# A change to a kernel

A Trainium2 kernel in raw Bass. Each change is traced through the code before it is run; then its result is given, and at the end why.

## The inputs

From the reference program:

~~~python
kernel_name = 'mk_prb_d1_jaxref_r8_e60e9e'
~~~

The reference program's inputs, by name, type and shape:

~~~text
L0_attn_x: float32 [4, 512, 256]
L0_attn_Wq: float32 [2048, 256]
L0_attn_Wk: float32 [2048, 256]
L0_attn_Wv: float32 [2048, 256]
L0_attn_Wa: float32 [2048, 256]
L0_attn_ba: float32 [2048]
L0_attn_Wb: float32 [16, 256]
L0_attn_bb: float32 [16]
L0_attn_conv_q_w: float32 [2048, 1, 4]
L0_attn_conv_q_b: float32 [2048]
L0_attn_conv_k_w: float32 [2048, 1, 4]
L0_attn_conv_k_b: float32 [2048]
L0_attn_conv_v_w: float32 [2048, 1, 4]
L0_attn_conv_v_b: float32 [2048]
L0_attn_Wg: float32 [2048, 256]
L0_attn_ln_g: float32 [128]
L0_attn_ln_b: float32 [128]
L0_attn_Wo: float32 [256, 2048]
L0_ffn_W_router: float32 [256, 8]
L0_ffn_W_gate: float32 [256, 688]
L0_ffn_W_up: float32 [256, 688]
L0_ffn_W_down: float32 [688, 256]
L0_ffn_sA_gate: float32 [256, 8]
L0_ffn_sB_gate: float32 [8, 688]
L0_ffn_sA_up: float32 [256, 8]
L0_ffn_sB_up: float32 [8, 688]
L0_ffn_sA_down: float32 [688, 8]
L0_ffn_sB_down: float32 [8, 256]
L0_ffn_A_gate: float32 [8, 256, 8]
L0_ffn_B_gate: float32 [8, 8, 688]
L0_ffn_A_up: float32 [8, 256, 8]
L0_ffn_B_up: float32 [8, 8, 688]
L0_ffn_A_down: float32 [8, 688, 8]
L0_ffn_B_down: float32 [8, 8, 256]
L0_ffn_expert_bias: float32 [8]
~~~

## The kernel

This version passes the check below. Parts that the changes do not touch are left out, as marked.

~~~python
from contextlib import ExitStack
import concourse.bass as bass
from concourse import mybir
F32 = mybir.dt.float32
ALU = mybir.AluOpType
ACT = mybir.ActivationFunctionType
AX = mybir.AxisListType
B, T, D, H, DH = 4, 512, 256, 16, 128
NP = B * H
NT = B * T
KC = 4
E, R, DFF = 8, 8, 688
C = 16
BL = 4
NB = C // BL
NSUP = T // C
HALO = (KC - 1) * B
NI = 2 * C
LR = E * R + R
NF = (DFF + 127) // 128
FW = (DFF + NF - 1) // NF
FT = [min(FW, DFF - FW * f) for f in range(NF)]
NX = NT // 128
CH = 512
NCH = NT // CH
OFF = [0, 7, 12, 15]
K_SCALE = float(DH) ** -0.5
HALF = NP // 2
PC = 256
NPC = NT // PC
PT_ = PC // B
PSC = PT_ // C
OSC = CH // B // C
# ... lines 34 to 40 left out
NSMALL = WR0 + 2 * E
PIECES = []
# ... lines 43 to 46 left out
NPIECE = [len(x) for x in PIECES]
NXP = 4
NWK = 2 * sum(NPIECE) + 2 * NXP
WK0 = [2 * sum(NPIECE[:m]) for m in range(NB)]
NR = 16
SLOTS = [list(range(0, 5)), list(range(5, 10)), list(range(10, 14)), list(range(14, 18))]
ADD_AT = [[(0, 0), (1, 0), (1, 1), (2, 1), (3, 2)], [(0, 1), (1, 1), (2, 0), (2, 1), (3, 2)],
          [(0, 1), (1, 1), (2, 1), (3, 2)], [(0, 1), (1, 1), (2, 1), (3, 2)]]
NQ = 3 * H // 4
JOBS, FIRST, EXTRA = [], [], []
# ... lines 57 to 62 left out
NJ = len(JOBS)
WSLOT = {"q": 0, "k": 1, "v": 2, "a": 3}
TAPS = KC - 1
def build(nc, x_tm, wqT, wkT, wvT, waT, wgT, woT, small, w_gate, w_up, w_down, a_gate, b_gate,
          a_up, b_up, a_down, b_down, out):
    def dram(name, shape):
        return nc.dram_tensor(name, shape, F32, kind="Internal").ap()
# ... lines 70 to 72 left out
    bv_d = dram("bv_d", (NSUP, 128, C * NP))
    a_d = dram("a_d", (NSUP, 128, C * NP))
    o_d = dram("o_d", (NSUP, 128, C * NP))
    with ExitStack() as ctx:
        def sb(name, shape):
            return ctx.enter_context(nc.sbuf_tensor(name, shape, F32))
        def sem(name):
            return ctx.enter_context(nc.semaphore(name))
        XNT = sb("XNT", [128, 2, HALO + NT])
        SM = sb("SM", [128, NSMALL])
        ident = sb("ident", [128, 128])
        ones = sb("ones", [128, 128])
        maskG = sb("maskG", [128, HALF])
        maskKT = sb("maskKT", [128, 2])
        mask8 = sb("mask8", [128, 8])
        mask4 = sb("mask4", [128, 4])
        eps = sb("eps", [128, 1])
        NARENA = 48256
        arena = sb("arena", [128, NARENA])
        CW = SM[:, CW0:CW0 + 3 * KC * H].rearrange("p (x i h) -> p x i h", x=3, i=KC)
        CB = SM[:, CB0:CB0 + 3 * H].rearrange("p (x h) -> p x h", x=3)
        BA = SM[:, BA0:BA0 + H]
        BB = SM[:, BB0:BB0 + H]
        LNG, LNB = SM[:, LN0:LN0 + 1], SM[:, LN0 + 1:LN0 + 2]
        WB = SM[:, WB0:WB0 + 2 * H].rearrange("p (c h) -> p c h", c=2)
        EB = SM[:, EB0:EB0 + E]
        WR = SM[:, WR0:WR0 + 2 * E].rearrange("p (c e) -> p c e", c=2)
        pos = [0]
        def take(n):
            pos[0] += n
            assert pos[0] <= NARENA
            return arena[:, pos[0] - n:pos[0]]
        W4 = take(4 * 2 * H * DH).rearrange("p (x c n) -> p x c n", x=4, c=2)
        after_w4 = pos[0]
        KQST = take(PSC * NI * NP)
        KRST = take(PSC * C * NP)
        BVST = take(PSC * C * NP)
        AST = take(PSC * C * NP)
        BETA = take(PSC * C * NP)
        PRE = take(2 * 4 * (HALO + PC)).rearrange("p (s h n) -> p s h n", s=2, h=4)
        ACC = take(3 * 4 * PC).rearrange("p (s h n) -> p s h n", s=3, h=4)
        SIG = take(2 * 4 * PC).rearrange("p (s h n) -> p s h n", s=2, h=4)
        def by_head(tile, h, nh=1, te=1, e=0):
            v = tile.rearrange("p (t e g b h) -> p e g h t b", e=te, g=2, b=B, h=8)[:, e, h // 8]
            return v[:, h % 8:h % 8 + nh]
        pos[0] = 0
        S = take(NP * DH).rearrange("v (p k) -> v p k", p=NP)
        Sr = S.rearrange("v (u a r e) k -> v u r a e k", u=4, a=2, r=4)
        Xf = [take(NI * NP)]
        PTZ = take(4 * 8 * DH).rearrange("r (g s v) -> r g s v", g=4, s=8)
        KTBf = [take(2048)]
        assert pos[0] <= after_w4
        KQf = [take(NI * NP) for _ in range(2)]
        KRf = [take(C * NP) for _ in range(2)]
        BVf = [take(C * NP)]
        Af = [take(C * NP)]
        assert pos[0] <= after_w4 + PSC * NI * NP
        BVf.append(take(C * NP))
        Af.append(take(C * NP))
        assert pos[0] <= after_w4 + PSC * (NI + C) * NP
        STR = take(2 * 4 * DH).rearrange("k (s a e v) -> k s a e v", s=2, a=2, e=2)
        Xf.append(take(NI * NP))
        KTBf.insert(0, take(2048))
        X = [x.rearrange("v (i p) -> v i p", p=NP) for x in Xf]
        KTB = [x.rearrange("r (s e k) -> r s e k", s=8, e=2) for x in KTBf]
        KQ = [x.rearrange("k (i p) -> k i p", p=NP) for x in KQf]
        KR = [x.rearrange("k (a t p) -> k a t p", a=2, p=HALF) for x in KRf]
        BV = [x.rearrange("v (t p) -> v t p", p=NP) for x in BVf]
        A = [x.rearrange("v (t p) -> v t p", p=NP) for x in Af]
        W = take(C * NP).rearrange("v (a t p) -> v a t p", a=2, p=HALF)
        PR = take(16 * NP).rearrange("k (i p) -> k i p", p=NP)
        GBD = take(2 * 24 * HALF).rearrange("r (a i p) -> r a i p", a=2, i=24)
        G2 = take(8 * NI * 8).rearrange("r (s i p) -> r s i p", s=8, p=8)
        PPf = take(C * NP)
        PP = PPf.rearrange("v (p t) -> v p t", t=C)
        WHT = PPf[:, 0:256]
        TT = PPf[:, 256:256 + 7 * NP].rearrange("v (a i p) -> v a i p", a=2, i=7)
        KP = take(C * NP).rearrange("k (p t) -> k p t", t=C)
        PTf = take(8 * DH)
        PT = PTf.rearrange("r (s v) -> r s v", s=8)
        OT = take(C * NP)
        SFX = [take(NB * 3 * NP).rearrange("v (m j p) -> v m j p", m=NB, j=3) for _ in range(2)]
        ABL = [take(NB * NP).rearrange("v (m p) -> v m p", m=NB) for _ in range(2)]
        ASF = [take(NB * NP).rearrange("v (m p) -> v m p", m=NB) for _ in range(2)]
        ACH = [take(NP) for _ in range(2)]
        WGT = take(2 * H * DH).rearrange("p (c n) -> p c n", c=2)
        wgt_at = pos[0] - 2 * H * DH
        pos[0] = 0
        WO = take(H * D).rearrange("p (h d) -> p h d", h=H)
        OC = take(OSC * C * NP)
        GATE = take(H * CH).rearrange("p (h n) -> p h n", h=H)
        BASEC = take(4 * D).rearrange("p (q d) -> p q d", q=4)
        SQO = take(2 * CH).rearrange("p (s n) -> p s n", s=2)
        STD = take(2 * CH).rearrange("p (s n) -> p s n", s=2)
        RSTD = take(2 * CH).rearrange("p (s n) -> p s n", s=2)
        NRM = take(2 * CH).rearrange("p (s n) -> p s n", s=2)
        AFF = take(2 * CH).rearrange("p (s n) -> p s n", s=2)
        Z = take(2 * CH).rearrange("p (s n) -> p s n", s=2)
        YT = take(2 * CH).rearrange("p (c n) -> p c n", c=2)
# ... lines 172 to 174 left out
        XIN = take(NX * D).rearrange("p (n d) -> p n d", n=NX)
        XNf = take(NX * D)
        XN = XNf.rearrange("p (n d) -> p n d", n=NX)
        GT = XNf[:, 0:NX * 64].rearrange("p (n a b) -> p n a b", n=NX, a=E)
        EQ = XNf[:, 1024:1024 + NX * 64].rearrange("p (n a b) -> p n a b", n=NX, a=E)
        WEXP = XNf[:, 2048:2048 + NX * LR].rearrange("p (n l) -> p n l", n=NX)
        HID = XNf[:, 0:NF * CH].rearrange("p (f t) -> p f t", f=NF)
        WG = take(2 * DFF).rearrange("p (c f) -> p c f", c=2)
        WU = take(2 * DFF).rearrange("p (c f) -> p c f", c=2)
        WD = take(NF * D).rearrange("p (f d) -> p f d", f=NF)
        BG = take(DFF)
        BU = take(DFF)
        AD = take(NF * LR).rearrange("p (f l) -> p f l", f=NF)
        AG = take(2 * LR).rearrange("p (c l) -> p c l", c=2)
        AU = take(2 * LR).rearrange("p (c l) -> p c l", c=2)
        BD = take(D)
        WT = take(NT)
        XAG = take(CH)
        XAU = take(CH)
        SG = take(2 * CH).rearrange("p (s t) -> p s t", s=2)
        SQ = SG.rearrange("p s t -> p (s t)")
        HAD = take(CH)
        BASE = take(2 * D).rearrange("p (s d) -> p s d", s=2)
        ST8 = take(8 * NX).rearrange("p (k n) -> p k n", k=8)
        SC = take(NX * E).rearrange("p (n e) -> p n e", n=NX)
        BI = take(NX * E).rearrange("p (n e) -> p n e", n=NX)
        RK = take(NX * E).rearrange("p (n e) -> p n e", n=NX)
        tri = take(E * E).rearrange("p (e f) -> p e f", e=E)
        PS = ctx.enter_context(nc.psum_tensor("PS", [128, 8 * 512], F32))
        def bank(i, n=512, k=1):
            return PS[:, 512 * i:512 * i + n * k]
        ld_x = [sem(f"ld_x{c}") for c in range(4)]
        ld_small, ld_ffn, ld_attn = sem("ld_small"), sem("ld_ffn"), sem("ld_attn")
        consts, masks = sem("consts"), sem("masks")
        ln_step, ln_var, ln_std, xn_ready = sem("ln_step"), sem("ln_var"), sem("ln_std"), sem("xn_ready")
        xnT_psum, xnT_ready = sem("xnT_psum"), sem("xnT_ready")
# ... lines 211 to 216 left out
        base_stored = [sem(f"base_stored{i}") for i in range(2)]
        job_full, job_free = sem("job_full"), sem("job_free")
        tap_add, sig_ready, silu_done = sem("tap_add"), sem("sig_ready"), sem("silu_done")
        k_scaled, v_silu, kr_staged = sem("k_scaled"), sem("v_silu"), sem("kr_staged")
        kq_stored, kr_stored, bv_stored, a_stored = sem("kq_stored"), sem("kr_stored"), sem("bv_stored"), sem("a_stored")
        in_ready = [sem(f"in_ready{i}") for i in range(2)]
        zeros, sfx = sem("zeros"), sem("suffix_products")
        up_psum, s_updated, s_scaled = sem("up_psum"), sem("s_updated"), sem("s_scaled")
        st_psum, st_ready, ro_psum, x_ready = sem("st_psum"), sem("st_ready"), sem("ro_psum"), sem("x_ready")
        prod_ready, bcast_psum = sem("prod_ready"), sem("bcast_psum")
        wk_full, wk_free = sem("work_full"), sem("work_free")
        w_ready, x_decayed, wg_ready, x_step = sem("w_ready"), sem("x_decayed"), sem("wg_ready"), sem("x_step")
        what_ready, x_blk = sem("what_ready"), sem("x_block_decayed")
        wht_psum, wht_ready = sem("wht_psum"), sem("wht_ready")
        kp_ready, kt_psum, kt_ready = sem("kp_ready"), sem("kt_psum"), sem("kt_ready")
        p_ready, pt_psum, pt_ready, ptz_ready = sem("p_ready"), sem("pt_psum"), sem("pt_ready"), sem("ptz_ready")
        o_ready, o_stored = sem("o_ready"), sem("o_stored")
        ld_last, ld_wo, oc_in, centre_ready = sem("ld_last"), sem("ld_wo"), sem("oc_in"), sem("centre_ready")
        gate_psum, gate_raw, gate_ready, base_in = sem("gate_psum"), sem("gate_raw"), sem("gate_ready"), sem("base_in")
        cen_psum, squared, var_psum, std = sem("cen_psum"), sem("squared"), sem("var_psum"), sem("std")
        rstd, normed, affine, gated = sem("rstd"), sem("normed"), sem("affine"), sem("gated")
        y_step, y_ready, yt_psum, fin, out_stored = sem("y_step"), sem("y_ready"), sem("yt_psum"), sem("out_tile"), sem("out_stored")
        block = ctx.enter_context(nc.Block())
        x_v = x_tm.rearrange("(n p) d -> p n d", p=128)
        @block.sync
        def _(sp):
            for c in range(4):
                sp.dma_start(XIN[:, 4 * c:4 * c + 4, :], x_v[:, 4 * c:4 * c + 4, :]).then_inc(ld_x[c], 16)
            n_ffn = 0
            for dst, src in ((WG, w_gate.rearrange("(c p) f -> p c f", p=128)),
                             (WU, w_up.rearrange("(c p) f -> p c f", p=128)),
# ... lines 248 to 265 left out
            def store_chunk(c, which):
                for dst, tile, staged, count, stored in (
                        (kq_d, KQST, silu_done, c * NQ + 2 * NQ // 3 + 3, kq_stored),
                        (kr_d, KRST, kr_staged, c * (NQ // 3) + NQ // 3, kr_stored),
                        (bv_d, BVST, silu_done, c * NQ + NQ + 3, bv_stored),
                        (a_d, AST, job_free, c * NJ + NJ + 8, a_stored))[which]:
                    sp.wait_ge(staged, count)
                    sp.dma_start(dst[bass.ds(c * PSC, PSC)].rearrange("s k x -> k s x"),
                                 tile.rearrange("k (s x) -> k s x", s=PSC)).then_inc(stored, 16)
            with sp.Fori(0, NPC - 1) as c:
                store_chunk(c, slice(0, 4))
            store_chunk(NPC - 1, slice(0, 2))
            def load(n, c):
                for dst, src in ((KQf, kq_d), (KRf, kr_d), (BVf, bv_d), (Af, a_d)):
                    s = src[n] if isinstance(n, int) else src[bass.ds(n, 1)].rearrange("s k x -> k (s x)")
                    sp.dma_start(dst[c], s).then_inc(in_ready[c], 16)
            def store_outputs(n):
                sp.wait_ge(o_ready, n + 2)
                sp.dma_start(o_d[bass.ds(n, 1)].rearrange("s v x -> v (s x)"), OT).then_inc(o_stored, 16)
# ... lines 285 to 290 left out
            for stored in (bv_stored, a_stored):
                sp.wait_ge(stored, 16 * NPC + 16)
            for stored in base_stored:
                sp.wait_ge(stored, 16 * NX // 2 + 16)
# ... lines 295 to 325 left out
        def _(pool):
            pool.dma_start(SM[:, :], small).then_inc(ld_small, 16)
            nc.gpsimd.memset(ident[:, :], 0.0).then_inc(consts, 1)
            nc.gpsimd.memset(tri[:, :, :], 1.0).then_inc(consts, 1)
            nc.gpsimd.memset(ones[:, :], 1.0).then_inc(consts, 1)
# ... lines 331 to 335 left out
            nc.gpsimd.affine_select(out=tri[:, :, :], in_=tri[:, :, :], compare_op=ALU.is_gt, fill=0.0,
                                    base=0, pattern=[[1, E], [-1, E]], channel_multiplier=0).then_inc(consts, 1)
            pool.wait_ge(job_full, NPC * NJ)
            nc.gpsimd.memset(S[:, :, :], 0.0).then_inc(zeros, 1)
        @block.scalar
        def _(act):
# ... lines 342 to 366 left out
            for _ in range(8):
                nc.scalar.nop().then_inc(job_free, 1)
            with act.Fori(0, NPC) as c:
                def job(g):
# ... lines 371 to 385 left out
                def sigmoid(x):
                    act.wait_ge(tap_add, (c * NQ + x + 1) * (4 * TAPS))
                    nc.scalar.activation(SIG[:, x % 2], ACC[:, x % 3], ACT.Sigmoid).then_inc(sig_ready, 1)
                def stage_keys(x):
                    act.wait_ge(k_scaled, c * (NQ // 3) + x - NQ // 3 + 1)
                    if x == NQ // 3:
                        act.wait_ge(kr_stored, c * 16 + 16)
                    for h in range(4):
                        hh = 4 * (x - NQ // 3) + h
                        ins = nc.scalar.copy(KRST.rearrange("k (s g t b h) -> k g h s t b", s=PSC, g=2, b=B, h=8)[:, hh // 8, hh % 8],
                                             ACC[:, x % 3, h, :].rearrange("k (s t b) -> k s t b", s=PSC, b=B))
                    ins.then_inc(kr_staged, 1)
                for x in range(NQ):
                    act.wait_ge(silu_done, c * NQ + x + 1)
                    if NQ // 3 <= x - 3 < 2 * NQ // 3:
                        act.wait_ge(kr_staged, c * (NQ // 3) + x - 3 - NQ // 3 + 1)
                    for h in range(4):
                        job(FIRST[x] + h)
                    if x == 0:
                        act.wait_ge(silu_done, c * NQ + 3)
                    if x == NQ // 3:
                        act.wait_ge(a_stored, c * 16 + 16)
                    for g in EXTRA[x]:
                        job(g)
                    if x > 0:
                        sigmoid(x - 1)
                    if NQ // 3 <= x - 2 < 2 * NQ // 3:
                        stage_keys(x - 2)
                sigmoid(NQ - 1)
            act.wait_ge(zeros, 6)
            nc.scalar.nop().then_inc(o_ready, 1)
            for _ in range(8):
                nc.scalar.nop().then_inc(ptz_ready, 1)
            with act.Fori(0, NSUP // 2) as i:
                for c in range(2):
                    n = i * 2 + c
                    d = 1 - c
                    def copies(k):
                        j = k - 2
                        if 0 <= j < NR:
                            u, r = divmod(j, 4)
                            act.wait_ge(ro_psum, n * NR + j + 1)
                            for e in range(2):
                                ins = nc.scalar.copy(X[d].rearrange("v i (u a r e) -> v u r e a i", u=4, a=2, r=4)[:, u, r, e],
                                                     bank(5).rearrange("v (a e i q) -> v e q a i", a=2, e=2, q=4)[:, e, 2 * (r % 2) + e])
                            ins.then_inc(x_ready, 1)
                        j = k - 1
                        if 0 <= j < NR:
# ... lines 434 to 437 left out
                    def decay(k):
                        if k < NR:
                            u, r = divmod(k, 4)
                            act.wait_ge(s_updated, n * NR + k + 1)
                            for a in range(2):
                                for e in range(2):
                                    p = 16 * u + 8 * a + 2 * r + e
                                    ins = nc.scalar.mul(S[:, p, :], S[:, p, :], ACH[c][:, p:p + 1])
                            ins.then_inc(s_scaled, 1)
                    act.wait_ge(in_ready[c], i * 64 + 64)
                    nc.scalar.copy(KP.rearrange("k (a p) t -> k a t p", a=2), KR[c]).then_inc(kp_ready, 1)
                    act.wait_ge(o_ready, n + 1)
                    for m in range(NB):
                        for k in SLOTS[m]:
                            if m < NB - 1 and k == SLOTS[m][-1]:
                                act.wait_ge(wht_psum, n * 3 + m + 1)
                                nc.scalar.copy(WHT, bank(0, 256)).then_inc(wht_ready, 1)
                            copies(k)
                            decay(k)
                        if m < 2:
                            act.wait_ge(kt_psum, n * 2 + m + 1)
                            for s in range(4):
                                for e in range(2):
                                    ins = nc.scalar.mul(KTB[c][:, 4 * m + s, e, :], bank(0)[:, DH * s:DH * (s + 1)], maskKT[:, e:e + 1])
                            ins.then_inc(kt_ready, 1)
                    for k in range(2):
                        act.wait_ge(pt_psum, n * 2 + k + 1)
                        nc.scalar.copy(PT[:, 4 * k:4 * k + 4, :], bank(7 * k).rearrange("r (s v) -> r s v", s=4)).then_inc(pt_ready, 1)
                    act.wait_ge(pt_ready, n * 2 + 2)
                    for k in range(2):
                        for g in range(4):
                            nc.scalar.mul(PTZ[:, g, 4 * k:4 * k + 4, :], PT[:, 4 * k:4 * k + 4, :], mask4[:, g:g + 1]).then_inc(ptz_ready, 1)
                    act.wait_ge(x_step, n * C + C)
                    act.wait_ge(o_stored, n * 16 + 16)
                    nc.scalar.copy(OT.rearrange("v (t p) -> v t p", p=NP), X[c].rearrange("v (t e) p -> v e t p", e=2)[:, 1]).then_inc(o_ready, 1)
            act.wait_ge(o_stored, 16 * NSUP + 16)
            for h in range(H):
                act.wait_ge(gate_psum, h + 1)
                nc.scalar.copy(GATE[:, h, :], bank(h % 4)).then_inc(gate_raw, 1)
            def gate_sigmoid(q, count):
                act.wait_ge(gate_raw, count)
                g = GATE[:, 4 * q:4 * q + 4, :]
                nc.scalar.activation(g, g, ACT.Sigmoid).then_inc(gate_ready, 1)
            def project_out(c, more):
                for h in range(H + 4 if more else H + 2):
                    if h < H:
                        act.wait_ge(cen_psum, c * H + h + 1)
                        nc.scalar.activation(SQO[:, h % 2, :], bank(h % 3), ACT.Square).then_inc(squared, 1)
                    if 0 <= h - 1 < H:
                        act.wait_ge(var_psum, c * H + h)
                        nc.scalar.activation(STD[:, (h - 1) % 2, :], bank(4 + (h - 1) % 2), ACT.Sqrt, bias=eps[:, 0:1], scale=1.0 / DH).then_inc(std, 1)
                    if 0 <= h - 2 < H:
                        act.wait_ge(normed, c * H + h - 1)
# ... lines 491 to 507 left out
            with act.Fori(0, NCH - 1) as c:
                project_out(c, True)
            project_out(NCH - 1, False)
        @block.vector
        def _(dve):
            tt = nc.vector.tensor_tensor
            for c in range(4):
                cs = slice(4 * c, 4 * c + 4)
                dve.wait_ge(ld_x[c], 16)
                nc.vector.tensor_reduce(ST8[:, 0, cs], XIN[:, cs, :], AX.X, ALU.add).then_inc(ln_step, 1)
                dve.wait_ge(ln_step, 5 * c + 1)
                nc.vector.tensor_scalar(ST8[:, 3, cs], ST8[:, 0, cs], -1.0 / D, None, ALU.mult).then_inc(ln_step, 1)
                dve.wait_ge(ln_step, 5 * c + 2)
                tt(XN[:, cs, :], XIN[:, cs, :], ST8[:, 3, cs].unsqueeze(2).to_broadcast([128, 4, D]), ALU.add).then_inc(ln_step, 1)
                dve.wait_ge(ln_step, 5 * c + 3)
                tt(SQ.rearrange("p (n d) -> p n d", n=4), XN[:, cs, :], XN[:, cs, :], ALU.mult).then_inc(ln_step, 1)
                dve.wait_ge(ln_step, 5 * c + 4)
                nc.vector.tensor_reduce(ST8[:, 1, cs], SQ.rearrange("p (n d) -> p n d", n=4), AX.X, ALU.add).then_inc(ln_var, 1)
                dve.wait_ge(ln_std, c + 1)
                nc.vector.reciprocal(ST8[:, 4, cs], ST8[:, 2, cs]).then_inc(ln_step, 1)
                dve.wait_ge(ln_step, 5 * c + 5)
                tt(XN[:, cs, :], XN[:, cs, :], ST8[:, 4, cs].unsqueeze(2).to_broadcast([128, 4, D]), ALU.mult).then_inc(xn_ready, 1)
            dve.wait_ge(consts, 7)
            nc.vector.tensor_reduce(maskG[:, :], ident[:, :].rearrange("r (j p) -> r p j", p=HALF), AX.X, ALU.add).then_inc(masks, 1)
            nc.vector.tensor_reduce(mask8[:, :], ident[:, :].rearrange("r (p t) -> r p t", p=8), AX.X, ALU.add).then_inc(masks, 1)
            nc.vector.tensor_reduce(mask4[:, :], ident[:, :].rearrange("r (g x) -> r g x", g=4), AX.X, ALU.add).then_inc(masks, 1)
            nc.vector.tensor_reduce(maskKT[:, :], ident[:, :].rearrange("r (g e i) -> r e g i", g=4, e=2), AX.XY, ALU.add).then_inc(masks, 1)
            dve.wait_ge(ld_small, 16)
            dve.wait_ge(scores, 1)
            steps = [0]
            def link(ins):
                ins.then_inc(rt_step, 1)
                steps[0] += 1
                dve.wait_ge(rt_step, steps[0])
            link(tt(BI[:, :, :], SC[:, :, :], EB.unsqueeze(1).to_broadcast([128, NX, E]), ALU.add))
            other = BI.unsqueeze(2).to_broadcast([128, NX, E, E])
            own = BI.unsqueeze(3).to_broadcast([128, NX, E, E])
            dve.wait_ge(xnT_ready, 8)
            link(tt(GT, other, own, ALU.is_gt))
            link(tt(EQ, other, own, ALU.is_equal))
            link(tt(EQ, EQ, tri[:, :, :].unsqueeze(1).to_broadcast([128, NX, E, E]), ALU.mult))
            link(tt(GT, GT, EQ, ALU.add))
            link(nc.vector.tensor_reduce(RK[:, :, :], GT, AX.X, ALU.add))
            link(nc.vector.tensor_scalar(RK[:, :, :], RK[:, :, :], 1.5, None, ALU.is_lt))
            link(tt(RK[:, :, :], RK[:, :, :], SC[:, :, :], ALU.mult))
            link(nc.vector.tensor_reduce(ST8[:, 5, :], RK[:, :, :], AX.X, ALU.add))
            link(nc.vector.tensor_scalar(ST8[:, 5, :], ST8[:, 5, :], 1e-8, None, ALU.add))
            link(nc.vector.reciprocal(ST8[:, 6, :], ST8[:, 5, :]))
            link(nc.vector.tensor_scalar(ST8[:, 6, :], ST8[:, 6, :], 1.0 / R, None, ALU.mult))
            link(tt(RK[:, :, :], RK[:, :, :], ST8[:, 6, :].unsqueeze(2).to_broadcast([128, NX, E]), ALU.mult))
            link(nc.vector.memset(WEXP[:, :, E * R:LR], 1.0 / R))
            link(nc.vector.tensor_copy(WEXP[:, :, 0:E * R].rearrange("p n (e r) -> p n e r", e=E),
                                       RK.unsqueeze(3).to_broadcast([128, NX, E, R])))
            assert steps[0] == 15
            dve.wait_ge(wT_ready, 4)
            nc.vector.nop().then_inc(had_ready, 1)
            with dve.Fori(0, NCH) as c:
                wt = WT[0:LR, bass.ds(c * CH, CH)]
# ... lines 566 to 576 left out
                for q in range(4):
                    dve.wait_ge(ffn_psum, c * 4 + q + 1)
                    dve.wait_ge(base_stored[q % 2], c * 32 + 16 * (q // 2) + 16)
                    tt(BASE[:, q % 2, :], bank(6 + q % 2, D), XIN[:, bass.ds(c * 4 + q, 1), :].rearrange("p a d -> p (a d)"), ALU.add).then_inc(base_ready, 1)
            for _ in range(3):
                nc.vector.nop().then_inc(silu_done, 1)
            with dve.Fori(0, NPC) as c:
                def conv(x):
                    kind = JOBS[FIRST[x]][0]
                    w = "qkv".index(kind)
                    dve.wait_ge(job_free, c * NJ + 8 + FIRST[x] + 4)
                    for i in range(TAPS):
                        for h in range(4):
                            hh = 4 * (x % (NQ // 3)) + h
                            if i > 0:
                                dve.wait_ge(tap_add, (c * NQ + x) * (4 * TAPS) + 4 * (i - 1) + h + 1)
                            acc = ACC[:, x % 3, h, :]
                            nc.vector.scalar_tensor_tensor(acc, PRE[:, x % 2, h, B * i:B * i + PC], CW[:, w, i, hh:hh + 1], acc, ALU.mult, ALU.add).then_inc(tap_add, 1)
                def finish(x):
                    kind, h0, _ = JOBS[FIRST[x]]
                    acc, sig = ACC[:, x % 3], SIG[:, x % 2]
                    acc_t = acc.rearrange("p h (t b) -> p h t b", b=B)
                    dve.wait_ge(sig_ready, c * NQ + x + 1)
                    if kind == "q":
                        if x == 0:
                            dve.wait_ge(kq_stored, c * 16 + 16)
                        tt(by_head(KQST, h0, 4, 2, 1), acc_t, sig.rearrange("p h (t b) -> p h t b", b=B), ALU.mult).then_inc(silu_done, 1)
                    elif kind == "k":
                        nc.vector.scalar_tensor_tensor(acc, sig, K_SCALE, acc, ALU.mult, ALU.mult).then_inc(k_scaled, 1)
                        dve.wait_ge(k_scaled, c * (NQ // 3) + x - NQ // 3 + 1)
                        tt(by_head(KQST, h0, 4, 2, 0), acc_t, by_head(BETA, h0, 4), ALU.mult).then_inc(silu_done, 1)
                    else:
                        tt(acc, acc, sig, ALU.mult).then_inc(v_silu, 1)
                        dve.wait_ge(v_silu, c * (NQ // 3) + x - 2 * NQ // 3 + 1)
                        if x == 2 * NQ // 3:
                            dve.wait_ge(bv_stored, c * 16 + 16)
                        tt(by_head(BVST, h0, 4), acc_t, by_head(BETA, h0, 4), ALU.mult).then_inc(silu_done, 1)
                for x in range(NQ):
                    conv(x)
                    if x > 0:
                        finish(x - 1)
                finish(NQ - 1)
            def decays(base, c):
                A4 = Af[c].rearrange("v (m j p) -> v m j p", m=NB, j=BL)
                nc.vector.tensor_copy(SFX[c][:, :, 2, :], A4[:, :, 3, :]).then_inc(sfx, 1)
                tt(SFX[c][:, :, 1, :], A4[:, :, 2, :], A4[:, :, 3, :], ALU.mult).then_inc(sfx, 1)
                dve.wait_ge(sfx, base + 2)
                tt(SFX[c][:, :, 0, :], A4[:, :, 1, :], SFX[c][:, :, 1, :], ALU.mult).then_inc(sfx, 1)
                dve.wait_ge(sfx, base + 3)
                tt(ABL[c], A4[:, :, 0, :], SFX[c][:, :, 0, :], ALU.mult).then_inc(sfx, 1)
                dve.wait_ge(sfx, base + 4)
                nc.vector.tensor_copy(ASF[c][:, 2, :], ABL[c][:, 3, :]).then_inc(sfx, 1)
                tt(ASF[c][:, 1, :], ABL[c][:, 2, :], ABL[c][:, 3, :], ALU.mult).then_inc(sfx, 1)
                dve.wait_ge(sfx, base + 6)
                tt(ASF[c][:, 0, :], ABL[c][:, 1, :], ASF[c][:, 1, :], ALU.mult).then_inc(sfx, 1)
                dve.wait_ge(sfx, base + 7)
                tt(ACH[c], ABL[c][:, 0, :], ASF[c][:, 0, :], ALU.mult).then_inc(sfx, 1)
            def prods(m, j, c):
                t = BL * m + j
                e, hi = 2 * t + 1, 2 * BL * (m + 1)
                tt(PR[:, OFF[j]:OFF[j] + hi - e, :].rearrange("k i (a p) -> k a i p", a=2), KQ[c][:, e:hi, :].rearrange("k i (a p) -> k a i p", a=2),
                   KR[c][:, :, t, :].unsqueeze(2).to_broadcast([128, 2, hi - e, HALF]), ALU.mult).then_inc(prod_ready, 1)
            dve.wait_ge(job_full, NPC * NJ)
            for tile in (PTZ[:, :, :, :], KTBf[1], Xf[0]):
                nc.vector.memset(tile, 0.0).then_inc(zeros, 1)
            dve.wait_ge(bv_stored, 16 * NPC + 16)
            dve.wait_ge(a_stored, 16 * NPC + 16)
            dve.wait_ge(in_ready[0], 64)
            for c in range(2):
                nc.vector.memset(ASF[c][:, NB - 1, :], 1.0).then_inc(zeros, 1)
            dve.wait_ge(zeros, 6)
            decays(0, 0)
            for j in range(BL):
                prods(0, j, 0)
            with dve.Fori(0, NSUP // 2) as i:
                for c in range(2):
                    n = i * 2 + c
                    d = 1 - c
                    Xc = X[c]
                    wk = n * NWK
                    def mask_piece(m, u):
                        if m < NB - 1:
                            half, a, b = PIECES[m][u]
                            k = WK0[m] + u
                            dve.wait_ge(wk_full, wk + k + 1)
                            tt(GBD[:, half, a - 8:b - 8, :], bank(3 + k % 2)[:, 0:HALF * (b - a)].rearrange("r (i p) -> r i p", p=HALF),
                               maskG[:, :].unsqueeze(1).to_broadcast([128, b - a, HALF]), ALU.mult).then_inc(wk_free, 1)
                        else:
                            k = WK0[m] + u
                            dve.wait_ge(wk_full, wk + k + 1)
                            tt(G2[:, 2 * u:2 * u + 2].rearrange("r s i p -> r (s i) p"), bank(3 + k % 2).rearrange("r (x p) -> r x p", p=8),
                               mask8[:, :].unsqueeze(1).to_broadcast([128, 2 * NI, 8]), ALU.mult).then_inc(wk_free, 1)
                    def add_updates(m, at):
                        for k, x in zip(SLOTS[m], ADD_AT[m]):
                            if x == at and k < NR:
                                u, r = divmod(k, 4)
                                dve.wait_ge(up_psum, n * NR + k + 1)
                                sv = Sr[:, u, r].rearrange("v a e k -> v a (e k)")
                                tt(sv, sv, bank(7).rearrange("v (a x) -> v a x", a=2), ALU.add).then_inc(s_updated, 1)
                    for m in range(NB):
                        hi = 2 * BL * (m + 1)
                        for j in range(BL):
# ... lines 679 to 702 left out
                            xs = Xc[:, e:hi, :].rearrange("v i (a p) -> v a i p", a=2)
                            tt(xs, xs, TT[:, :, 0:hi - e, :], ALU.add).then_inc(x_step, 1)
                            add_updates(m, (j, 1))
                        wl = W[:, :, BL * m:BL * m + 3, :]
                        tt(wl, wl, SFX[c][:, m, :, :].rearrange("v j (a p) -> v a j p", a=2), ALU.mult).then_inc(what_ready, 1)
                        if m < NB - 1:
# ... lines 709 to 711 left out
                            for u, (half, a, b) in enumerate(PIECES[m]):
                                k = WK0[m] + NPIECE[m] + u
                                dve.wait_ge(wk_full, wk + k + 1)
                                xs = Xc[:, a:b, HALF * half:HALF * (half + 1)]
                                tt(xs, xs, bank(3 + k % 2)[:, 0:HALF * (b - a)].rearrange("v (i p) -> v i p", p=HALF), ALU.add).then_inc(wk_free, 1)
                            dve.wait_ge(wk_free, wk + WK0[m + 1])
                    dve.wait_ge(what_ready, n * NB + NB)
                    for a in range(2):
                        ps = slice(HALF * a, HALF * (a + 1))
                        tt(PP[:, ps, :].rearrange("v p (m j) -> v m j p", j=BL), W[:, a, :, :].rearrange("v (m j) p -> v m j p", j=BL),
                           ASF[c][:, :, ps].unsqueeze(2).to_broadcast([128, NB, BL, HALF]), ALU.mult).then_inc(p_ready, 1)
                    decays(n * 8 + 8, d)
                    dve.wait_ge(x_ready, n * NR + NR)
                    for u in range(NXP):
                        k = WK0[NB - 1] + NXP + u
                        dve.wait_ge(wk_full, wk + k + 1)
                        xs = X[d][:, :, 16 * u:16 * u + 16].rearrange("v i (a p) -> v a i p", a=2)
                        tt(xs, xs, bank(3 + u).rearrange("v (a i p) -> v a i p", a=2, p=8), ALU.add).then_inc(wk_free, 1)
                    dve.wait_ge(wk_free, wk + NWK)
            nc.vector.nop().then_inc(fin, 1)
            dve.wait_ge(oc_in, 16)
            nc.vector.tensor_scalar(centre, ident[:, :], -1.0 / DH, None, ALU.add).then_inc(centre_ready, 1)
            with dve.Fori(0, NCH) as c:
                for h in range(H + 1):
                    if h < H:
                        dve.wait_ge(std, c * H + h + 1)
                        nc.vector.reciprocal(RSTD[:, h % 2, :], STD[:, h % 2, :]).then_inc(rstd, 1)
                        dve.wait_ge(rstd, c * H + h + 1)
                        tt(NRM[:, h % 2, :], bank(h % 3), RSTD[:, h % 2, :], ALU.mult).then_inc(normed, 1)
# ... lines 741 to 749 left out
                for q in range(4):
                    dve.wait_ge(yt_psum, c * 4 + 2 * (q // 2) + 2)
                    tt(BASEC[:, q, :], bank(4 + q // 2)[:, D * (q % 2):D * (q % 2 + 1)], BASEC[:, q, :], ALU.add).then_inc(fin, 1)
        @block.tensor
        def _(pe):
# ... lines 755 to 775 left out
            with pe.Fori(0, NCH) as c:
# ... lines 777 to 798 left out
                for q in range(4):
# ... lines 800 to 803 left out
                    if q == 0:
                        pe.wait_ge(had_ready, c + 2)
                    mm(bank(6 + q % 2, D), HAD[0:LR, 128 * q:128 * (q + 1)], BD[0:LR, :], start=False, stop=True).then_inc(ffn_psum, 1)
            pe.wait_ge(base_ready, NX)
            pe.wait_ge(ld_attn, 16 * 4)
            with pe.Fori(0, NPC) as c:
                for g, (kind, h0, nh) in enumerate(JOBS):
                    pe.wait_ge(job_free, c * NJ + g + 1)
                    cols = HALO + PC if kind in "qkv" else PC
                    for k in range(nh):
                        for kt in range(2):
                            if kind == "b":
                                w = WB[:, kt, h0 + k:h0 + k + 1].to_broadcast([128, 128])
                            else:
                                w = W4[:, WSLOT[kind], kt, DH * (h0 + k):DH * (h0 + k + 1)]
                            ins = mm(bank(g % 8)[:, cols * k:cols * (k + 1)], w,
                                     XNT[:, kt, bass.ds(c * PC + (HALO + PC - cols), cols)], start=(kt == 0), stop=(kt == 1))
                    ins.then_inc(job_full, 1)
            def broadcast_products(prod_count):
                pe.wait_ge(prod_ready, prod_count)
                for a in range(2):
                    mm(bank(1 + a).rearrange("v (i p) -> v i p", p=HALF), ones[:, :], PR[:, :, HALF * a:HALF * (a + 1)], start=True, stop=True).then_inc(bcast_psum, 1)
            def key_products(m, u, c):
                half, a, b = PIECES[m][u]
                k = WK0[m] + u
                mm(bank(3 + k % 2)[:, 0:HALF * (b - a)].rearrange("r (i p) -> r i p", p=HALF), KR[c][:, half, BL * m:BL * (m + 1), :].rearrange("k t p -> k (t p)"),
                   KQ[c][:, a:b, HALF * half:HALF * (half + 1)], start=True, stop=True).then_inc(wk_full, 1)
            pe.wait_ge(in_ready[0], 64)
            pe.wait_ge(zeros, 6)
            broadcast_products(BL)
            for u in range(2):
                key_products(0, u, 0)
            with pe.Fori(0, NSUP // 2) as i:
                for c in range(2):
                    n = i * 2 + c
                    d = 1 - c
                    wk = n * NWK
                    def update(k):
                        if k < NR:
                            u, r = divmod(k, 4)
                            if k > 0:
                                pe.wait_ge(s_updated, n * NR + k)
                            if u % 2 == 0:
                                pe.wait_ge(ptz_ready, n * 8 + 4 * (u // 2) + r + 1)
                            for a in range(2):
                                s = 2 * u + a
                                ins = mm(bank(7)[:, 256 * a:256 * (a + 1)], PTZ[:, r, s, :], KTB[d][:, s].rearrange("r e k -> r (e k)"), start=True, stop=True)
                            ins.then_inc(up_psum, 1)
                    def read(k):
                        j = k - 2
                        if 0 <= j < NR:
                            u, r = divmod(j, 4)
                            if j == 0:
                                pe.wait_ge(in_ready[d], (i + 1 + c) * 64)
                            else:
                                pe.wait_ge(x_ready, n * NR + j)
                            pe.wait_ge(st_ready, n * NR + j + 1)
                            for a in range(2):
                                for e in range(2):
                                    q = 2 * a + e
                                    p0 = 16 * u + 8 * a + 4 * (r // 2)
                                    ins = mm(bank(5)[:, 4 * NI * q:4 * NI * (q + 1)].rearrange("v (i p) -> v i p", p=4), STR[:, j % 2, a, e, :],
                                             KQ[d][:, :, p0:p0 + 4], start=True, stop=True)
                            ins.then_inc(ro_psum, 1)
                        j = k - 1
                        if 0 <= j < NR:
                            u, r = divmod(j, 4)
                            pe.wait_ge(s_scaled, n * NR + j + 1)
                            if j > 0:
                                pe.wait_ge(st_ready, n * NR + j)
                            for a in range(2):
                                for e in range(2):
                                    q = 2 * a + e
                                    ins = nc.tensor.transpose(bank(6)[:, DH * q:DH * (q + 1)], Sr[:, u, r, a, e, :], ident[:, :])
                            ins.then_inc(st_psum, 1)
                    def products(m, u):
                        k = WK0[m] + u
                        pe.wait_ge(wk_free, wk + k - 1)
                        if m < NB - 1:
                            key_products(m, u, c)
                        else:
                            for a in range(2):
                                s = 2 * u + a
                                ins = mm(bank(3 + k % 2)[:, 256 * a:256 * (a + 1)].rearrange("r (i p) -> r i p", p=8), KP[:, 8 * s:8 * s + 8, :].rearrange("k p t -> k (p t)"),
                                         KQ[d][:, :, 8 * s:8 * s + 8], start=True, stop=True)
                            ins.then_inc(wk_full, 1)
                    for m in range(NB):
# ... lines 891 to 904 left out
                        if m < NB - 1:
                            pe.wait_ge(wht_ready, n * 3 + m + 1)
                            for u, (half, a, b) in enumerate(PIECES[m]):
                                k = WK0[m] + NPIECE[m] + u
                                pe.wait_ge(wk_free, wk + k - 1)
                                mm(bank(3 + k % 2)[:, 0:HALF * (b - a)].rearrange("r (i p) -> r i p", p=HALF), WHT[:, 128 * half:128 * (half + 1)], GBD[:, half, a - 8:b - 8, :],
                                   start=True, stop=True).then_inc(wk_full, 1)
                            pe.wait_ge(wg_ready, n * C + BL * (m + 1))
                            broadcast_products(n * C + BL * (m + 2))
# ... lines 914 to 920 left out
                        else:
                            pe.wait_ge(wg_ready, n * C + C)
                            broadcast_products(n * C + C + BL)
                            pe.wait_ge(s_updated, n * NR + NR)
                            pe.wait_ge(p_ready, n * 2 + 2)
                            for s in range(8):
                                ins = nc.tensor.transpose(bank(7 * (s // 4))[:, 128 * (s % 4):128 * (s % 4 + 1)], PP[:, 8 * s:8 * s + 8, :].rearrange("v q t -> v (q t)"), ident[:, :])
                                if s % 4 == 3:
                                    ins.then_inc(pt_psum, 1)
                            pe.wait_ge(pt_ready, n * 2 + 2)
                            for u in range(NXP):
                                k = WK0[m] + NXP + u
# ... lines 933 to 944 left out
            pe.wait_ge(wk_free, NWK * NSUP)
            pe.wait_ge(pt_ready, 2 * NSUP)
            def gate(h, xs, b):
                for kt in range(2):
                    ins = mm(bank(b), WGT[:, kt, DH * h:DH * (h + 1)], xs[kt], start=(kt == 0), stop=(kt == 1))
                ins.then_inc(gate_psum, 1)
            def project_out(c, more):
                for h in range(H + 4 if more else H + 3):
                    if h < H:
# ... lines 954 to 958 left out
                        mm(bank(h % 3).rearrange("v (t b) -> v t b", b=B), centre,
                           OC.rearrange("v (t g b h) -> v g h t b", g=2, b=B, h=8)[:, h // 8, h % 8], start=True, stop=True).then_inc(cen_psum, 1)
                    j = h - 1
                    if 0 <= j < H:
# ... lines 963 to 966 left out
                        pe.wait_ge(squared, c * H + j + 1)
                        mm(bank(4 + j % 2), ones[:, :], SQO[:, j % 2, :], start=True, stop=True).then_inc(var_psum, 1)
                    j = h - 3
                    if 0 <= j < H:
# ... lines 971 to 992 left out
def kernel(**inputs):
# ... lines 994 to 997 left out
    def attn(k):
        return a["L0_attn_" + k]
    def ffn(k):
        return a["L0_ffn_" + k]
    def per_head(v):
        return np.moveaxis(v.reshape(H, DH, -1), 0, -1).reshape(DH, -1)
    def two_tiles(v):
        return v.reshape(2, 128, -1).transpose(1, 0, 2).reshape(128, -1)
    def rows(v):
        return np.broadcast_to(v[None, :], (128, v.shape[0]))
    def lora_a(experts, shared):
        return np.concatenate([experts.transpose(1, 0, 2).reshape(shared.shape[0], -1), shared], axis=1)
    def lora_b(experts, shared):
        return np.concatenate([experts.reshape(-1, shared.shape[1]), shared], axis=0)
# ... lines 1012 to 1027 left out
    args = [nc.dram_tensor(k, v.shape, mybir.dt.from_np(v.dtype), kind="ExternalInput").ap() for k, v in arrays.items()]
    args.append(nc.dram_tensor("out", (NT, D), F32, kind="ExternalOutput").ap())
# ... lines 1030 to 1034 left out
~~~

## The check

Each version is built for the chip and then run in the instruction-level simulator with its race detector on. The run must end, and the outputs must be finite and agree with the reference within bounds. A version can fail by a data race, a semaphore race, a deadlock, NaN or inf, wrong values, a read of memory that it has not written, or a refusal by the build. The simulator fills memory that was never written with NaN and refuses most reads of bytes that still belong to an earlier tile. The race detector takes semaphore waits and drains, with what follows from them, as order. Queue order serves between TensorE's matmuls and transposes, except in the row-tile case below; on another engine it does not order a compute instruction's write after an earlier compute instruction's read, whatever the distance. It also counts as data races, when nothing orders them, two engines on one PSUM bank and 32-partition quadrant, reads included; two matmuls from different row tiles of one tiling mode into one bank and quadrant; and two Pool instructions in which different Q7 cores both read or both write the same 16 partitions, the cores being counted from each operand's start partition. A wait on an engine's compute instruction covers its earlier compute instructions. Most reads of SBUF or PSUM bytes last written under another tensor's name are refused, padding included.

## Change 1, to the kernel above

~~~diff
--- before.py
+++ after.py
@@ -85,7 +85,6 @@
         maskG = sb("maskG", [128, HALF])
         maskKT = sb("maskKT", [128, 2])
         mask8 = sb("mask8", [128, 8])
-        mask4 = sb("mask4", [128, 4])
         eps = sb("eps", [128, 1])
         NARENA = 48256
         arena = sb("arena", [128, NARENA])
@@ -119,7 +118,6 @@
         S = take(NP * DH).rearrange("v (p k) -> v p k", p=NP)
         Sr = S.rearrange("v (u a r e) k -> v u r a e k", u=4, a=2, r=4)
         Xf = [take(NI * NP)]
-        PTZ = take(4 * 8 * DH).rearrange("r (g s v) -> r g s v", g=4, s=8)
         KTBf = [take(2048)]
         assert pos[0] <= after_w4
         KQf = [take(NI * NP) for _ in range(2)]
@@ -229,7 +227,7 @@
         what_ready, x_blk = sem("what_ready"), sem("x_block_decayed")
         wht_psum, wht_ready = sem("wht_psum"), sem("wht_ready")
         kp_ready, kt_psum, kt_ready = sem("kp_ready"), sem("kt_psum"), sem("kt_ready")
-        p_ready, pt_psum, pt_ready, ptz_ready = sem("p_ready"), sem("pt_psum"), sem("pt_ready"), sem("ptz_ready")
+        p_ready, pt_psum, pt_ready = sem("p_ready"), sem("pt_psum"), sem("pt_ready")
         o_ready, o_stored = sem("o_ready"), sem("o_stored")
         ld_last, ld_wo, oc_in, centre_ready = sem("ld_last"), sem("ld_wo"), sem("oc_in"), sem("centre_ready")
         gate_psum, gate_raw, gate_ready, base_in = sem("gate_psum"), sem("gate_raw"), sem("gate_ready"), sem("base_in")
@@ -414,8 +412,6 @@
                 sigmoid(NQ - 1)
             act.wait_ge(zeros, 6)
             nc.scalar.nop().then_inc(o_ready, 1)
-            for _ in range(8):
-                nc.scalar.nop().then_inc(ptz_ready, 1)
             with act.Fori(0, NSUP // 2) as i:
                 for c in range(2):
                     n = i * 2 + c
@@ -463,10 +459,6 @@
                     for k in range(2):
                         act.wait_ge(pt_psum, n * 2 + k + 1)
                         nc.scalar.copy(PT[:, 4 * k:4 * k + 4, :], bank(7 * k).rearrange("r (s v) -> r s v", s=4)).then_inc(pt_ready, 1)
-                    act.wait_ge(pt_ready, n * 2 + 2)
-                    for k in range(2):
-                        for g in range(4):
-                            nc.scalar.mul(PTZ[:, g, 4 * k:4 * k + 4, :], PT[:, 4 * k:4 * k + 4, :], mask4[:, g:g + 1]).then_inc(ptz_ready, 1)
                     act.wait_ge(x_step, n * C + C)
                     act.wait_ge(o_stored, n * 16 + 16)
                     nc.scalar.copy(OT.rearrange("v (t p) -> v t p", p=NP), X[c].rearrange("v (t e) p -> v e t p", e=2)[:, 1]).then_inc(o_ready, 1)
@@ -530,7 +522,6 @@
             dve.wait_ge(consts, 7)
             nc.vector.tensor_reduce(maskG[:, :], ident[:, :].rearrange("r (j p) -> r p j", p=HALF), AX.X, ALU.add).then_inc(masks, 1)
             nc.vector.tensor_reduce(mask8[:, :], ident[:, :].rearrange("r (p t) -> r p t", p=8), AX.X, ALU.add).then_inc(masks, 1)
-            nc.vector.tensor_reduce(mask4[:, :], ident[:, :].rearrange("r (g x) -> r g x", g=4), AX.X, ALU.add).then_inc(masks, 1)
             nc.vector.tensor_reduce(maskKT[:, :], ident[:, :].rearrange("r (g e i) -> r e g i", g=4, e=2), AX.XY, ALU.add).then_inc(masks, 1)
             dve.wait_ge(ld_small, 16)
             dve.wait_ge(scores, 1)
@@ -637,7 +628,7 @@
                 tt(PR[:, OFF[j]:OFF[j] + hi - e, :].rearrange("k i (a p) -> k a i p", a=2), KQ[c][:, e:hi, :].rearrange("k i (a p) -> k a i p", a=2),
                    KR[c][:, :, t, :].unsqueeze(2).to_broadcast([128, 2, hi - e, HALF]), ALU.mult).then_inc(prod_ready, 1)
             dve.wait_ge(job_full, NPC * NJ)
-            for tile in (PTZ[:, :, :, :], KTBf[1], Xf[0]):
+            for tile in (PTf, KTBf[1], Xf[0]):
                 nc.vector.memset(tile, 0.0).then_inc(zeros, 1)
             dve.wait_ge(bv_stored, 16 * NPC + 16)
             dve.wait_ge(a_stored, 16 * NPC + 16)
@@ -843,11 +834,10 @@
                             u, r = divmod(k, 4)
                             if k > 0:
                                 pe.wait_ge(s_updated, n * NR + k)
-                            if u % 2 == 0:
-                                pe.wait_ge(ptz_ready, n * 8 + 4 * (u // 2) + r + 1)
+                            rows = slice(32 * r, 32 * r + 32)
                             for a in range(2):
                                 s = 2 * u + a
-                                ins = mm(bank(7)[:, 256 * a:256 * (a + 1)], PTZ[:, r, s, :], KTB[d][:, s].rearrange("r e k -> r (e k)"), start=True, stop=True)
+                                ins = mm(bank(7)[:, 256 * a:256 * (a + 1)], PT[rows, s, :], KTB[d][rows, s].rearrange("r e k -> r (e k)"), start=True, stop=True)
                             ins.then_inc(up_psum, 1)
                     def read(k):
                         j = k - 2
~~~

### Trace

1. The diff, hunk by hunk.
   - `mask4`, a 128x4 tensor outside the arena, is removed.
   - `PTZ`, 4*8*128 = 4096 words of the arena, is removed, so every later `take` of that layout moves down by 4096.
   - Semaphore `ptz_ready` goes, with its eight starting nops on ScalarE.
   - ScalarE loses the wait `pt_ready, n * 2 + 2` and the eight masked copies into `PTZ`.
   - VectorE loses the `mask4` reduction and its increment of `masks`.
   - The memset list has `PTf` in place of `PTZ`; `zeros` is still raised three times there.
   - `update` drops its `ptz_ready` wait and reads `PT[rows, s, :]` and `KTB[d][rows, s]`, with rows 32r to 32r+31, into bank 7.

2. Arithmetic of the new matmul. Rows of `PT` for one s are (8 heads, 16 steps), so rows 32r to 32r+31 are heads 8s+2r and 8s+2r+1. `mask4` was 1 for group g on rows 32g to 32g+31, so the old product summed zeros elsewhere. For r=0, 1 and 3 the slices are 0:32, 32:64 and 96:128, the same nonzero rows. `maskKT` still separates e inside the 32 rows. The values are equal.

3. Is a K=32 operand legal? Both operands start at 0, 32, 64 or 96, and the Trainium skill's TensorE page lists those as row-tile positions. The output is 128 partitions by 256 columns of bank 7. The helper `mm` is partly unseen; the printed operands fit.

4. Do row tiles collide in bank 7? The PSUM page says that different row tiles may not write one bank together. Update k=1 (row tile 32) waits `s_updated, n * NR + 1`, which VectorE raises on the add that has read bank 7 after `up_psum`. The middle trip k=7 and the last k=15 wait likewise. The two matmuls inside one update share a row tile. Before the `PP` transposes stands `pe.wait_ge(s_updated, n * NR + NR)`. Closed between updates.

5. Is k=0 of the next n ordered without `ptz_ready`? TensorE has `pe.wait_ge(pt_ready, n * 2 + 2)` before the last products of n. That covers both ScalarE copies of bank 0 and bank 7 into `PT`, and, being later on ScalarE, the `KTB[c]` writes that n+1 reads as `KTB[d]`. Overwriting `PT` in n waits `pt_psum`, raised by transposes that follow every update of n. For n=0, `pe.wait_ge(zeros, 6)` covers the memsets of `PTf` and `KTBf[1]`. Closed.

6. Counts. `zeros` is still 3 + 2 on VectorE and 1 on Pool, so 6. No printed line waits on `ptz_ready`. `masks` now reaches 3 instead of 4; no printed line waits on it, and any wait in a left-out part is not guessed at. The `maskKT` read on ScalarE follows `act.wait_ge(zeros, 6)`, which covers the earlier VectorE reductions.

7. Addresses, in words per partition. Projection phase: `W4` 0–16384, `KQST` to 24576, `KRST` to 28672, `BVST` to 32768, `AST` to 36864, `BETA` to 40960, `PRE` to 43104, `ACC` to 46176, `SIG` to 48224.
   Recurrence phase after the change: `S` to 8192, `Xf[0]` to 10240, the first `KTBf` to 12288, `KQf` to 16384, `KRf` to 18432, `BVf`/`Af` (first pair) to 20480, second pair to 22528, `STR` to 23552, second `Xf` to 25600, inserted `KTBf` to 27648, `W` to 28672, `PR` to 29696, `GBD` to 31232, `G2` to 33280, `PPf` to 34304, `KP` to 35328, `PTf` 35328–36352, `OT` to 37376.
   The three asserts hold: 12288 <= 16384, 20480 <= 24576, 22528 <= 28672. Before, `PTZ` was 10240–14336, inside `W4`, and `PTf` was 39424–40448, inside `BETA`.

8. Who still uses 35328–36352 when the new memset runs? Those words lie inside `AST`, 32768–36864. The memset follows `dve.wait_ge(job_full, NPC * NJ)`. That semaphore is raised by TensorE, so it shows that `W4` has been read for the last time; this suited `PTZ`. It says nothing of the DMA that stores `AST`.

9. Do ScalarE's writes of `AST` race? VectorE's `finish(NQ - 1)` waits for the last `sig_ready`, and `sigmoid(NQ - 1)` is issued after every printed job call of the chunk. The body of `job` is left out, but ScalarE's earlier instructions are covered by that wait. This side closes.

10. Does the DMA read of `AST` race? `store_chunk` reads the whole `AST` tile into `a_d`, raising `a_stored` by 16. The printed final call is `store_chunk(NPC - 1, slice(0, 2))`, `kq_d` and `kr_d` only; the last `a_d` store must come after it, since `a_stored` is awaited to `16 * NPC + 16`. With NPC=8 that is 144, the starting 16 included. VectorE's only wait for it, `dve.wait_ge(a_stored, 16 * NPC + 16)`, comes after the memset loop. In the last chunk (c=7) ScalarE waits `a_stored, c * 16 + 16` = 128, which ends only the store of chunk 6. Nothing VectorE has met implies 144.

11. The overlap is therefore an unordered VectorE write of 1024 words against a DMA read of the same SBUF bytes. Can the timing of the store itself order them? SP issues it after `job_free` has its last count, and the memset waits for none of its completion. It may even zero `AST` before the DMA has read it, so that some decays of the last chunk become 0. The other two memsets, 8192–10240 and 10240–12288, stay in `W4` and are safe.

12. Other shifted places, briefly. `KRf`, `BVf` and `Af` now lie in `KQST`; `load` reads what the stores wrote, and its waits are partly left out. `KP` over `AST` waits `in_ready[c]`. The `ASF` memsets come after the `a_stored` wait. `WGT` moves to 40064–44160; its load is left out.

13. Ranking. The matmul rewrite and the removal of `ptz_ready` hold by steps 2 to 5. The memset of `PTf` over `AST` is unordered with the last store of `AST`, on every schedule, and comes before the recurrence loop begins. Wrong decays would be a consequence, but the race detector should report the unordered accesses first. A data race is forecast; the left-out waits on `masks` are the main doubt.

Verdict before the run: it fails with a data race (chance of passing: 5 in 100).

### Result

The version failed with a data race.

~~~text
RaceCondition: Single-core race (core 0)
WRITE(arena) without proper synchronization with prior op READ(arena) which is PE instruction #1641, but this WRITE is only synchronized with PE instructions through #1632. The current op is SDMA packets on HWDGE queue of SP (qSPDynamicHW) engines 0,1,2,3,4,5,6,7,8,9,10,11,12,13,14,15 (#65 on engine 0).
Prior Instruction I-4172 :  PE Matmult wait:S[job_free]>=R[PE_tmp_4169] out=[dt.float32@PS_set+1024:[[4096, 128], [1, 256]]] in=[dt.float32@XNT_set:R[PE_tmp_3866][[4120, 128], [1, 256]], dt.float32@arena_set+13824:[[48256, 128], [1, 128]]] start_tensor_calc=True stop_tensor_calc=False tile_size=(128, 128) tile_position=(0, 0) 
Current Instruction I-172 :  SP DMACopy wait:S[a_stored]>=128 out=[dt.float32@arena_set+12288:[[48256, 128], [1, 2048]]] in=[dt.float32@kq_d_set:[[2048, 128], [1, 2048]]] queue=qSPDynamicHW mode=Copy oob_is_err=True cce_op=AluOpType.bypass single_packet=False ant_dge_precooked=True  update:S[in_ready0]+=16
~~~

## Trying a fix

SP loads `KQf[0]` into words 12288–14336 while the prior TensorE matmul reads 13824, which is 3·4096 + 12·128: head 12 of weight "a" in `W4`. The order SP has met reaches TensorE only through #1632, not #1641. Removing `PTZ` shortened the `W4` overlay, so `KQf` fell from 16384, in `KQST`, into `W4`; `assert pos[0] <= after_w4` is only an upper bound. The repair must restart `KQf` at `after_w4`. That restores every later address, rather than adding waits for each moved tile, and takes `PTf` out of `AST`, the race of step 10. But `PTf` returns to 39424–40448 in `BETA`, which the last `finish` reads. VectorE queue order does not order its memset after that read, so a wait for `silu_done` at `NPC * NQ + 3` is also needed.

~~~diff
--- before.py
+++ after.py
@@ -121,4 +121,5 @@
         KTBf = [take(2048)]
         assert pos[0] <= after_w4
+        pos[0] = after_w4
         KQf = [take(NI * NP) for _ in range(2)]
         KRf = [take(C * NP) for _ in range(2)]
@@ -629,4 +630,5 @@
                    KR[c][:, :, t, :].unsqueeze(2).to_broadcast([128, 2, hi - e, HALF]), ALU.mult).then_inc(prod_ready, 1)
             dve.wait_ge(job_full, NPC * NJ)
+            dve.wait_ge(silu_done, NPC * NQ + 3)
             for tile in (PTf, KTBf[1], Xf[0]):
                 nc.vector.memset(tile, 0.0).then_inc(zeros, 1)
~~~

`KQf` and all later tiles regain their passing addresses, and the arena total is unchanged. The new wait counts three starting nops and 96 finishes, all earlier on VectorE, so it can be met; ScalarE's `BETA` writes are covered by the last `sig_ready`. `KTBf[1]` now lies at 10240–12288, later under `OC`; the left-out load likely waits for the last `o_ready`, which covers it. Left-out waits on `masks` and the row-tile updates remain the smaller risks. Chance of passing: 85 in 100.

The patched version passed the check.

The pass confirms that the two hunks together clear the reported race and let the 32-row matmuls run to agreeing outputs; neither hunk was tested alone, and the patched version was not run on a chip. The patch cures the fault. It gives up words 12288–16384, which this layout leaves unused in the recurrence phase. The restart is not the only repair of the reported pair, as the try's "must" suggests: a wait of SP for `job_full` at `NPC * NJ` before the first load would also put that load after the last read of `W4` (not run). For the `PTf` memset, a place after the `bv_stored` wait would also serve. The reading of the `OC` load rests on left-out lines.

## Why change 1 failed

The rule comes from the message: a DMA's write needs synchronization with a prior matmul's read of the same bytes. Before the change, the space that `PTZ` took put `KQf` exactly at `after_w4`, so the load reused `KQST` only and needed no order after the reads of `W4`. The lines that order it after the last store of `KQST` are left out. A chip could be harmed too: by the message no wait holds the load until these weights have been read, so decays could be wrong (not run).

The trace in hindsight. The trace forecast the data race from a pair other than the reported one, and step 13 was wrong that this pair would be reported first. Step 7 gives the range of `KQf`, but of the four buffers that `load` fills, step 12 looked only at "`KRf`, `BVf` and `Af`" and left out `KQf`, the buffer in the message. For `KP` over `AST` step 12 names only `in_ready[c]`, which is not shown to follow the last `AST` store: the load in the message waits for `a_stored` at 128, not 144. What orders `KP` is the earlier `act.wait_ge(zeros, 6)`, since VectorE raises its last two `zeros` after its wait for 144.

The trace's own pair, the `PTf` memset at 35328–36352 against the last `AST` store, recounts correctly and has no ordering printed line: VectorE's `a_stored` wait of 144 follows the memset. It is likely a second fault, not run to a report. The patched version lacks it, since `PTf` returns to `BETA`.

Step 13's doubt, "the left-out waits on `masks`", proved groundless: the patched version also raises `masks` only 3 times. The patched version keeps the 32-row matmuls, so steps 2 to 5 are borne out by its run; step 12 rested partly on left-out load waits.

To carry over. When a change deletes a buffer from a shared arena, compare every shifted buffer's new address range with the earlier layout's tiles, and check that its first writer, a DMA load included, is ordered after the last reads and writes of those bytes.
